# A change to a kernel

A Trainium2 kernel in raw Bass. Each change is traced through the code before it is run; then its result is given, and at the end why.

## The inputs

From the reference program:

~~~python
kernel_name = 'mk_xattn_seq_d2_seqx_r8_ae75f2'
~~~

The reference program's inputs, by name, type and shape:

~~~text
x: float32 [4, 256, 256]
ctx_2048: float32 [4, 256, 256]
mask_1x1xSxS2_fc1: float32 [1, 1, 256, 256]
mask_Bx1xSxS2_ff1: float32 [4, 1, 256, 256]
L0_xattn_ln1_s: float32 [256]
L0_xattn_ln1_b: float32 [256]
L0_xattn_w_qkv: float32 [256, 768]
L0_xattn_b_qkv: float32 [768]
L0_xattn_w_ao: float32 [256, 256]
L0_xattn_b_ao: float32 [256]
L0_xattn_ln2_s: float32 [256]
L0_xattn_ln2_b: float32 [256]
L0_xattn_w_q: float32 [256, 256]
L0_xattn_b_q: float32 [256]
L0_xattn_w_kv: float32 [256, 512]
L0_xattn_b_kv: float32 [512]
L0_xattn_w_co: float32 [256, 256]
L0_xattn_b_co: float32 [256]
L0_xattn_ln3_s: float32 [256]
L0_xattn_ln3_b: float32 [256]
L0_xattn_w1: float32 [256, 1024]
L0_xattn_b1: float32 [1024]
L0_xattn_w2: float32 [1024, 256]
L0_xattn_b2: float32 [256]
L1_xattn_ln1_scale: float32 [256]
L1_xattn_ln1_offset: float32 [256]
L1_xattn_wq1: float32 [256, 2048]
L1_xattn_bq1: float32 [2048]
L1_xattn_wk1: float32 [256, 2048]
L1_xattn_bk1: float32 [2048]
L1_xattn_wv1: float32 [256, 2048]
L1_xattn_bv1: float32 [2048]
L1_xattn_wo1: float32 [2048, 256]
L1_xattn_bo1: float32 [256]
L1_xattn_bias_k1: float32 [1, 1, 16, 128]
L1_xattn_bias_v1: float32 [1, 1, 16, 128]
L1_xattn_ln2_scale: float32 [256]
L1_xattn_ln2_offset: float32 [256]
L1_xattn_wq2: float32 [256, 2048]
L1_xattn_bq2: float32 [2048]
L1_xattn_wk2: float32 [256, 2048]
L1_xattn_bk2: float32 [2048]
L1_xattn_wv2: float32 [256, 2048]
L1_xattn_bv2: float32 [2048]
L1_xattn_wo2: float32 [2048, 256]
L1_xattn_bo2: float32 [256]
L1_xattn_bias_k2: float32 [1, 1, 16, 128]
L1_xattn_bias_v2: float32 [1, 1, 16, 128]
L1_xattn_ln_mlp_scale: float32 [256]
L1_xattn_ln_mlp_offset: float32 [256]
L1_xattn_w_fc1: float32 [256, 1024]
L1_xattn_b_fc1: float32 [1024]
L1_xattn_w_fc2: float32 [1024, 256]
L1_xattn_b_fc2: float32 [256]
~~~

## The kernel

This version passes the check below. Parts that the changes do not touch are left out, as marked.

~~~python
from contextlib import ExitStack
import concourse.bass as bass
import concourse.mybir as mybir
P = 128
B, S, D = 4, 256, 256
TOK = B * S
NT = TOK // P
KD = D // P
QT = S // P
H0, HD0 = 16, 16
H1, HD1 = 16, 128
FF = 1024
NF = FF // P
CH = 512
PAIRS = H1 // 2
PH = 2
STEPS = 2 * B
EPS = 1e-5
MASKED = 10000.0
HG = P // HD0
TURN_LAG, PV_LAG = 3, 4
SP = S + 2
VEC = {}
# ... lines 24 to 31 stand in the diff
ROWS = ("b_ao", "b_co", "b2", "bo1", "bo2", "b_fc2")
def build(nc, x_in, enc_in, mask_self, mask_cross, consts, vec_in, row_in, w_qkv_in, w_ao_in, w_q_in, w_kv_in,
          w_co_in, w1_in, w2_in, wf1_in, wf2_in, wqk_in, wv_in, wo_in, vb_in, out):
# ... lines 35 to 38 left out
    ds = bass.ds
    with ExitStack() as ctx:
        def sb(name, shape, dt=f32):
            return in_turn.enter_context(nc.sbuf_tensor(name, shape, dt))
        def sem(name):
            return ctx.enter_context(nc.semaphore(name))
        in_turn = ctx
        x_acc = sb("x_acc", [P, NT, D])
# ... lines 47 to 55 left out
        neg_half = sb("neg_half", [P, NT])
        zeros = sb("zeros", [P, 1])
        stats = sb("stats", [P, NT, 6])
        mean_var = sb("mean_var", [P, NT, 2])
        var_eps = sb("var_eps", [P, NT])
        rstd = sb("rstd", [P, NT])
        xn = sb("xn", [P, NT, D])
        w_up = sb("w_up", [P, KD, FF])
        w_down = sb("w_down", [P, NF, D])
        hT = sb("hT", [P, KD, TOK])
# ... lines 66 to 77 left out
        first = ExitStack()
# ... lines 79 to 84 left out
        hb = sb("hb", [P, KD, S])
# ... lines 86 to 103 left out
        hTh = sb("hTh", [P, KD, TOK], f32r)
        hTl = sb("hTl", [P, KD, TOK], f32r)
# ... lines 106 to 127 left out
        bank = [ctx.enter_context(nc.psum_tensor(f"bank{i}", [P, CH], f32)) for i in range(8)]
        d_x, d_enc, d_const, d_vec, d_row = sem("d_x"), sem("d_enc"), sem("d_const"), sem("d_vec"), sem("d_row")
        d_m, d_w0, d_up = sem("d_m"), sem("d_w0"), sem("d_up")
        d_up2 = sem("d_up2")
        d_qk = [sem("d_qk0"), sem("d_qk1")]
        d_v, d_o, d_vb, d_out = sem("d_v"), sem("d_o"), sem("d_vb"), sem("d_out")
        init = sem("init")
        enc_mm, enc_ev = sem("enc_mm"), sem("enc_ev")
# ... lines 136 to 142 stand in the diff
            "a_kp", "a_s", "a_t", "a_u", "a_p", "a_rs", "a_pn", "a_tmm", "a_tev", "a_pv", "a_cev"))
        a_qhi, a_khi = sem("a_qhi"), sem("a_khi")
        a_zero = sem("a_zero")
        a_omm, a_x = sem("a_omm"), sem("a_x")
        m_up, m_gelu, m_down, m_x = (sem(n) for n in ("m_up", "m_gelu", "m_down", "m_x"))
        w_qk, w_v, w_o, w_vb, kb = (sem(n) for n in ("w_qk", "w_v", "w_o", "w_vb", "kb"))
        g_mm, g_hi, g_lo = sem("g_mm"), sem("g_hi"), sem("g_lo")
        v_mm, v_t, v_hi, v_lo = sem("v_mm"), sem("v_t"), sem("v_hi"), sem("v_lo")
        s_mm, s_max, s_nm, s_exp, s_rs, s_pn = (sem(n) for n in ("s_mm", "s_max", "s_nm", "s_exp", "s_rs", "s_pn"))
        t_mm, t_hi, t_lo = sem("t_mm"), sem("t_hi"), sem("t_lo")
        pv_mm, c_hi, c_lo = sem("pv_mm"), sem("c_hi"), sem("c_lo")
        o_mm, o_x = sem("o_mm"), sem("o_x")
        PAST = 4
        def start_counts(eng, *signals):
            for signal in signals:
# ... lines 158 to 169 stand in the diff
            return i % 2 == 0
        def group_head(i):
            return (i % 4) // 2
        def held(eng, reg, value):
            if isinstance(value, int):
                return value
            eng.reg_mov(reg, value)
            return reg
        def all_l0(attention):
            def loop(eng):
                attention(0, 0, 0, True, (0, 1))
                with eng.Fori(1, B - 1) as b:
# ... lines 182 to 190 left out
        def _(sp):
            count_reg = sp.alloc_register()
            sp.dma_start(x_acc[:, :, :], x_in.rearrange("(t p) d -> p t d", p=P)).then_inc(d_x, 16)
            sp.dma_start(xn[:, :, :], enc_in.rearrange("(t p) d -> p t d", p=P)).then_inc(d_enc, 16)
# ... lines 195 to 221 left out
            with sp.Fori(1, B) as b:
                count = held(sp, count_reg, b * 2 + 2)
                sp.wait_ge(d_x, 16)
# ... lines 225 to 232 left out
            for j in range(NT // 2):
                sp.wait_ge(m_x, NT // 2 + j + 1)
                sp.dma_start(out[2 * j * P:(2 * j + 2) * P, :].rearrange("(t p) d -> p t d", p=P),
                             x_acc[:, 2 * j:2 * j + 2, :]).then_inc(d_out, 16)
            sp.wait_ge(d_out, 16 * (NT // 2))
        @block.gpsimd
        def _(pool):
            count_reg = pool.alloc_register()
# ... lines 241 to 246 left out
            pool.memset(neg_half[:, :], -0.5).then_inc(init, 1)
# ... lines 248 to 250 left out
            pool.tensor_scalar(bkh[:, :], vec[:, VEC["bias_k"]:VEC["bias_k"] + PH * H1], 1.0, 1.0,
                               ALU.mult, ALU.mult).then_inc(init, 1)
            pool.wait_ge(init, 4)
# ... lines 254 to 267 stand in the diff
                if h % HG == 0:
                    count = held(pool, count_reg, unit + 1)
                else:
                    count = None
                if isinstance(g, int) and g < 4:
                    used = None
                else:
                    used = held(pool, other_reg, g - 3)
                pool.wait_ge(init, 3)
                if count is not None:
                    pool.wait_ge(a_kev, count)
                if used is not None:
                    pool.wait_ge(a_s, used)
                for dst, src in ((kph, kxh), (kpl, kxl)):
                    pool.tensor_scalar(dst[h % 4][:, :], src[:, h // HG, :], head_rows[h % HG],
                                       -float(HD0) ** -0.5, ALU.mult, ALU.mult).then_inc(a_kp, 1)
            def normalise(g, h):
# ... lines 285 to 290 left out
                for t in range(QT):
                    pool.tensor_scalar(pn0[h % 4][:, t, :], p0[h % 2][:, t, :], rsum0[:, h % 4, t:t + 1], 1.0,
                                       ALU.mult, ALU.mult).then_inc(a_pn, 1)
            def attention0(a, kind, b, first, next):
# ... lines 295 to 299 left out
                for s in range(H0):
                    if s + 2 < H0:
                        key_rows(g + s + 2, s + 2, a * 2 + (s + 2) // HG)
                    elif next is not None:
                        key_rows(g + s + 2, s + 2 - H0, a * 2 + 2)
                    if s >= 1:
                        normalise(g + s - 1, s - 1)
                    elif not first:
                        normalise(g - 1, H0 - 1)
                    if s == 5 and next is not None:
                        layer_norm(ln_l0(a + 1, 0))
# ... lines 311 to 323 stand in the diff
                pool.wait_ge(w_qk, n * 4 + 2 * i + 1)
                split_lo(wqk_l[i][:, :, :, :], raw_qk[i][:, :, :, :], wqk_h[i][:, :, :, :], w_qk)
            def v_lo_(n):
                pool.wait_ge(w_v, n * 2 + 1)
                split_lo(wv_l[:, :, :], raw_v[:, :, :], wv_h[:, :, :], w_v)
            def v_bias_(n):
                pool.wait_ge(d_vb, n * 16 + 16)
                pool.wait_ge(v_t, PAST + n * 4)
# ... lines 332 to 342 left out
            def norm(g, s):
# ... lines 344 to 348 left out
                for t in range(QT):
                    pool.tensor_scalar(pn[s % 2][:, t, :], pr[s % 4][:, t, 0:S], rs[:, s % 4, t:t + 1], 1.0,
                                       ALU.mult, ALU.mult).then_inc(s_pn, 1)
            def value_lo(n, j):
                pool.wait_ge(v_hi, n * 4 + j + 1)
                pool.tensor_tensor(vl[:, 2 * j:2 * j + 2, :], vt[j % 2][:, :, :], vh[:, 2 * j:2 * j + 2, :],
                                   ALU.subtract).then_inc(v_lo, 1)
# ... lines 356 to 384 left out
            with pool.Fori(0, PH) as ph:
                n0 = ph * PAIRS
# ... lines 387 to 402 stand in the diff
            start_counts(act, s_exp)
            act.wait_ge(init, 3)
# ... lines 405 to 418 stand in the diff
                act.wait_ge(a_qmm, u + 1)
                act.activation(q0h[:, m, :], bank[7 - m][:, 0:S], ACT.Identity,
                               bias=col(("bq_s", "bq_c")[kind], m), scale=1.0).then_inc(a_qhi, 1)
            def keys(unit, kind):
                u, m = unit
                act.wait_ge(a_kmm, u + 1)
                act.activation(kxh[:, m, :], bank[6 + m][:, 0:S], ACT.Identity,
                               bias=col(("bk_s", "bk_c")[kind], m), scale=1.0).then_inc(a_khi, 1)
            def vals(unit):
                u, m = unit
                act.wait_ge(a_vmm, u + 1)
                for t in range(QT):
                    act.activation(v0[:, t, m * HG:(m + 1) * HG, 0:HD0], bank[7 - m][:, t * P:(t + 1) * P].rearrange(
                        "p (h d) -> p h d", h=HG), ACT.Copy).then_inc(a_vev, 1)
            def context(unit, kind):
                u, m = unit
                act.wait_ge(a_pv, u * HG + HG)
                act.activation(ct0[:, m, :], bank[4 + m][:, 0:S], ACT.Identity,
                               bias=col(("bv_s", "bv_c")[kind], m), scale=1.0).then_inc(a_cev, 1)
            def attention0(a, kind, b, first, next):
# ... lines 439 to 445 stand in the diff
                        act.wait_ge(a_pv, g - 1)
                    act.activation(pt0[h % 2][:, :, :], bank[2 + h % 2][:, :], ACT.Copy).then_inc(a_tev, 1)
# ... lines 448 to 452 left out
                for s in range(H0):
                    if s >= TURN_LAG or not first:
                        pt(g + s - TURN_LAG, (s - TURN_LAG) % H0)
                    act.wait_ge(a_u, (g + s) * 2 + 2)
                    if not (isinstance(g, int) and g + s < 2):
                        act.wait_ge(a_pn, (g + s) * 2 - 2)
                    for t in range(QT):
                        act.activation(p0[s % 2][:, t, :], um[s % 2][:, t, :], ACT.Exp, bias=umin[:, s % 2, t:t + 1],
                                       scale=-1.0, accum_out=psum0[:, s % 4, t:t + 1]).then_inc(a_p, 1)
# ... lines 462 to 475 left out
                    if s == 12:
                        context((a * 2, 0), kind)
                        if next is not None:
                            vals((a * 2 + 2, 0))
                if next is None:
                    for s in range(TURN_LAG):
                        pt(g + H0 + s - TURN_LAG, H0 + s - TURN_LAG)
                    context((a * 2 + 1, 1), kind)
            for j in range(NT // 2):
                act.wait_ge(enc_mm, j + 1)
                for k in range(KD):
# ... lines 487 to 500 stand in the diff
                hh, c = group_head(i), i // 4
                count = held(act, count_reg, PAST + grp + 1)
                act.wait_ge(d_vec, 16)
                act.wait_ge(g_mm, count)
                if group_is_key(i):
                    act.activation(kh[:, hh, 2 * c:2 * c + 2, 0:S], bank[6][:, :].rearrange(
                        "p (b s) -> p b s", b=2), ACT.Identity, bias=col("bk", head), scale=1.0).then_inc(g_hi, 1)
                else:
                    act.activation(qh[:, hh, c * CH:(c + 1) * CH], bank[6][:, :], ACT.Identity,
                                   bias=col("bq", head), scale=1.0).then_inc(g_hi, 1)
            def split_hi(hi, raw, loaded, count, s):
                act.wait_ge(loaded, count)
                act.activation(hi, raw, ACT.Copy).then_inc(s, 1)
            def v_weights(n):
                act.wait_ge(v_mm, PAST + n * 4)
                split_hi(wv_h[:, :, :], raw_v[:, :, :], d_v, n * 16 + 16, w_v)
            def o_weights(n):
                act.wait_ge(o_mm, PAST + n * 4)
                split_hi(wo_h[:, :, :], raw_o[:, :, :], d_o, n * 16 + 16, w_o)
            def qk_weights(n, i, groups_done):
                act.wait_ge(g_mm, PAST + groups_done)
                split_hi(wqk_h[i][:, :, :, :], raw_qk[i][:, :, :, :], d_qk[i], n * 16 + 16, w_qk)
            def value_hi(n, j):
                act.wait_ge(v_t, PAST + n * 4 + j + 1)
                act.activation(vh[:, 2 * j:2 * j + 2, :], vt[j % 2][:, :, :], ACT.Copy).then_inc(v_hi, 1)
            def pt_hi(g, s):
                act.wait_ge(t_mm, PAST + g + 1)
                act.activation(pth[s % 2][:, :, :], bank[4][:, :], ACT.Copy).then_inc(t_hi, 1)
            def ctx_hi(g, s, n):
# ... lines 530 to 533 left out
                act.activation(ch[:, hh, b * S:(b + 1) * S], bank[5][:, 0:S], ACT.Identity,
                               bias=col("bias_v", n * 2 + hh), scale=1.0).then_inc(c_hi, 1)
            def exps(g, s):
                act.wait_ge(s_nm, g + 1)
                for t in range(QT):
                    act.activation(pr[s % 4][:, t, :], bank[2 * (s % 2) + t][:, 0:S + 1], ACT.Exp,
                                   bias=nm[:, s % 4, t:t + 1], scale=float(HD1) ** -0.5,
                                   accum_out=sums[:, s % 4, t:t + 1]).then_inc(s_exp, 1)
            def pair(n, first, last):
                for s in range(STEPS):
# ... lines 544 to 568 left out
                        value_hi(n, 2)
                    if s == 4:
# ... lines 571 to 576 stand in the diff
                qk_weights(n0, 0, n0 * 8)
                act.wait_ge(w_qk, n0 * 4 + 2)
# ... lines 579 to 589 stand in the diff
                with act.Fori(1, PAIRS - 1) as p:
                    pair(n0 + p, False, False)
                n = n0 + (PAIRS - 1)
# ... lines 593 to 595 left out
                pt_hi(g + 6, 0)
                ctx_hi(g + 5, 5, n)
# ... lines 598 to 604 stand in the diff
            count_reg = dve.alloc_register()
# ... lines 606 to 628 stand in the diff
                ln_rows(call)
            def queries(unit, kind):
                u, m = unit
                dve.wait_ge(a_qhi, u + 1)
                dve.scalar_tensor_tensor(out=q0l[:, m, :], in0=bank[7 - m][:, 0:S], scalar=col(("bq_s", "bq_c")[kind], m),
                                         in1=q0h[:, m, :], op0=ALU.add, op1=ALU.subtract).then_inc(a_qev, 1)
            def keys(unit, kind):
                u, m = unit
                dve.wait_ge(a_khi, u + 1)
                dve.scalar_tensor_tensor(out=kxl[:, m, :], in0=bank[6 + m][:, 0:S], scalar=col(("bk_s", "bk_c")[kind], m),
                                         in1=kxh[:, m, :], op0=ALU.add, op1=ALU.subtract).then_inc(a_kev, 1)
            def take_mask(i, a):
                if i > 0:
                    loaded = held(dve, count_reg, i * 16 + 16)
                    used = held(dve, other_reg, a * (2 * H0))
                    dve.wait_ge(d_x, 16)
# ... lines 645 to 652 left out
            def add_out0(a, b):
                dve.wait_ge(a_omm, a + 1)
                xs = x_acc[:, ds(b * QT, QT), :]
                dve.tensor_tensor(xs, xs, bank[7][:, :].rearrange("p (t d) -> p t d", t=QT), ALU.add).then_inc(a_x, 1)
            def row_sums(g, h):
                dve.wait_ge(a_p, g * 2 + 2)
                dve.reciprocal(rsum0[:, h % 4, :], psum0[:, h % 4, :]).then_inc(a_rs, 1)
            def attention0(a, kind, b, first, next):
# ... lines 661 to 667 left out
                for s in range(H0):
                    g = a * H0 + s
# ... lines 670 to 673 left out
                    if s == 10 and next is not None:
                        queries((a * 2 + 2, 0), next[0])
                    if s == 11 and next is not None:
                        keys((a * 2 + 2, 0), next[0])
# ... lines 678 to 685 stand in the diff
                    if used is not None:
                        dve.wait_ge(a_p, used)
                    dve.wait_ge(a_t, count)
# ... lines 689 to 694 stand in the diff
                            dve.wait_ge(d_x, 16)
                            dve.wait_ge(a_x, count)
# ... lines 697 to 702 stand in the diff
                    row_sums(a * H0 + H0 - 1, H0 - 1)
                    add_out0(a, b)
                    dve.wait_ge(a_x, a + 1)
            dve.wait_ge(d_x, 16)
            dve.wait_ge(d_vec, 16)
# ... lines 708 to 723 stand in the diff
                dve.wait_ge(g_hi, n * 8 + (i if turn is None else turn) + 1)
                if group_is_key(i):
                    dve.scalar_tensor_tensor(out=kl[:, hh, 2 * c:2 * c + 2, 0:S],
                                             in0=bank[6][:, :].rearrange("p (b s) -> p b s", b=2),
                                             scalar=col("bk", head), in1=kh[:, hh, 2 * c:2 * c + 2, 0:S],
                                             op0=ALU.add, op1=ALU.subtract).then_inc(g_lo, 1)
                else:
                    dve.scalar_tensor_tensor(out=ql[:, hh, c * CH:(c + 1) * CH], in0=bank[6][:, :],
                                             scalar=col("bq", head), in1=qh[:, hh, c * CH:(c + 1) * CH],
                                             op0=ALU.add, op1=ALU.subtract).then_inc(g_lo, 1)
            def pt_lo(g, s):
                dve.wait_ge(t_hi, g + 1)
                dve.tensor_tensor(ptl[s % 2][:, :, :].rearrange("p t k -> p (t k)"), bank[4][:, :],
                                  pth[s % 2][:, :, :].rearrange("p t k -> p (t k)"), ALU.subtract).then_inc(t_lo, 1)
            def ctx_lo(g, s, n):
                hh, b = s % 2, s // 2
                dve.wait_ge(c_hi, g + 1)
                dve.scalar_tensor_tensor(out=cl[:, hh, b * S:(b + 1) * S], in0=bank[5][:, 0:S],
                                         scalar=col("bias_v", n * 2 + hh), in1=ch[:, hh, b * S:(b + 1) * S],
                                         op0=ALU.add, op1=ALU.subtract).then_inc(c_lo, 1)
            def row_max(g, s):
                dve.wait_ge(s_mm, PAST + g + 1)
# ... lines 746 to 749 left out
                dve.tensor_scalar(nm[:, s % 4, :], mx[:, s % 4, :], -float(HD1) ** -0.5, None,
                                  ALU.mult).then_inc(s_nm, 1)
            def row_recip(g, s):
                dve.wait_ge(s_exp, PAST + g * 2 + 2)
                dve.reciprocal(rs[:, s % 4, :], sums[:, s % 4, :]).then_inc(s_rs, 1)
            def values(n, j):
                dve.wait_ge(w_vb, n + 1)
                dve.wait_ge(v_lo, PAST + n * 4 + j - 1)
                dve.wait_ge(v_mm, PAST + n * 4 + j + 1)
                dve.tensor_tensor(vt[j % 2][:, :, :], bank[7][:, :].rearrange("p (t m) -> p t m", t=2),
                                  v_bias[:, :].unsqueeze(1).to_broadcast([P, 2, 2 * HD1]), ALU.add).then_inc(v_t, 1)
            def add_out(n, j):
                dve.wait_ge(o_mm, PAST + n * 4 + j + 1)
                xs = x_acc[:, 2 * j:2 * j + 2, :]
                dve.tensor_tensor(xs, xs, bank[7][:, :].rearrange("p (t d) -> p t d", t=2),
                                  ALU.add).then_inc(o_x, 1)
            def pair(n, first, last):
                for s in range(STEPS):
# ... lines 768 to 786 left out
                        values(n + 1, s // 2 - 2)
                    elif s in (0, 2, 4) and not first:
# ... lines 789 to 804 stand in the diff
                with dve.Fori(1, PAIRS - 1) as p:
                    pair(n0 + p, False, False)
                n = n0 + (PAIRS - 1)
                pair(n, False, True)
                g = n * STEPS
                row_recip(g + 7, 3)
                ctx_lo(g + 4, 4, n)
# ... lines 812 to 823 stand in the diff
            other_reg = pe.alloc_register()
            start_counts(pe, s_mm, g_mm, v_mm, o_mm, pv_mm, t_mm)
            pe.wait_ge(d_const, 16)
            pe.wait_ge(d_enc, 16)
            def mm3(dst, lh, ll, rh, rl, start, stop):
                pe.matmul(dst, lh, rh, start=start, stop=False)
                pe.matmul(dst, ll, rh, start=False, stop=False)
                return pe.matmul(dst, lh, rl, start=False, stop=stop)
            def transposes(src, j, bk, signal):
                for k in range(KD):
                    for t in range(2):
                        last = pe.transpose(bank[bk][:, k * S + t * P:k * S + (t + 1) * P],
                                            src[:, 2 * j + t, k * P:(k + 1) * P], ident)
                last.then_inc(signal, 1)
            for j in range(NT // 2):
# ... lines 839 to 851 stand in the diff
            def source(kind):
                return ((w_qkv, D, 2 * D, hb), (w_kv, 0, D, encb))[kind]
            def queries(unit, kind):
                u, m = unit
                wq = (w_qkv, w_q)[kind]
                for k in range(KD):
                    last = pe.matmul(bank[7 - m][:, 0:S], wq[:, k, m * P:(m + 1) * P], hb[:, k, :],
                                     start=(k == 0), stop=(k == KD - 1))
                last.then_inc(a_qmm, 1)
            def keys(unit, kind):
                u, m = unit
                w, koff, _, src = source(kind)
# ... lines 864 to 867 left out
            def vals(unit, kind):
                u, m = unit
                w, _, voff, src = source(kind)
# ... lines 871 to 895 left out
            def pv0(a, h):
# ... lines 897 to 902 left out
                at = h * (HD0 + P) - j * HD0
# ... lines 904 to 909 left out
            def out0(a, kind, t):
                if t == 0:
                    pe.wait_ge(a_cev, a * 2 + 2)
                    if not (isinstance(a, int) and a == 0):
                        pe.wait_ge(a_x, a)
# ... lines 915 to 917 left out
                                     (w_ao, w_co)[kind][:, k, :], start=False, stop=(k == KD - 1))
                if t == QT - 1:
# ... lines 920 to 926 stand in the diff
                    pe.wait_ge(a_qev, 1)
                    vals((0, 0), 0)
                for s in range(H0):
                    scores0(a, s)
                    if s >= TURN_LAG:
                        turn0(a * H0 + s - TURN_LAG, s - TURN_LAG)
                    elif not first:
                        turn0(a * H0 + s - TURN_LAG, s - TURN_LAG + H0)
# ... lines 935 to 948 left out
                    if s in (5, 6) and not first:
                        out0(a - 1, before(a, kind, b)[0], s - 5)
# ... lines 951 to 957 stand in the diff
                                pe.wait_ge(a_x, a)
                            queries((a * 2 + 2, 0), next[0])
                        if s == 10:
                            if next[0] == 1:
                                pe.wait_ge(a_encb, a - (B - 2))
                            keys((a * 2 + 2, 0), next[0])
                        if s == 12:
                            pe.wait_ge(a_qev, a * 2 + 3)
                            vals((a * 2 + 2, 0), next[0])
                if next is None:
                    for s in range(H0, H0 + PV_LAG):
                        if s - TURN_LAG < H0:
                            turn0(a * H0 + s - TURN_LAG, s - TURN_LAG)
# ... lines 971 to 973 left out
            pe.wait_ge(d_w0, 5 * 16)
            pe.wait_ge(d_row, 16)
# ... lines 976 to 985 stand in the diff
                            pe.wait_ge(m_gelu, n - 3)
                        for k in range(KD):
# ... lines 988 to 993 stand in the diff
                            pe.wait_ge(m_x, 2 * (2 * m + c) + j - 1)
                        for t in range(2):
                            dst = bank[4 + j][:, t * D:(t + 1) * D]
                            mm_bias(dst, bias_row)
                            for f in range(NF):
                                last = pe.matmul(dst, gelu[:, f, (2 * j + t) * P:(2 * j + t + 1) * P], w_down[:, f, :],
# ... lines 1000 to 1006 stand in the diff
                for k in range(KD):
                    last = mm3(bank[6][:, :], wqk_h[hh][:, w, k, :], wqk_l[hh][:, w, k, :],
                               src_h[:, k, c * CH:(c + 1) * CH], src_l[:, k, c * CH:(c + 1) * CH],
                               k == 0, k == KD - 1)
                last.then_inc(g_mm, 1)
            def scores(g, s):
                hh, b = s % 2, s // 2
                pe.wait_ge(s_exp, PAST + g * 2 - 2)
                for t in range(QT):
                    at = b * S + t * P
                    last = mm3(bank[2 * (s % 2) + t][:, 0:SP], qh[:, hh, at:at + P], ql[:, hh, at:at + P],
                               kh[:, hh, b, :], kl[:, hh, b, :], True, True)
                last.then_inc(s_mm, 1)
            def turn(g, s):
                pe.wait_ge(t_lo, PAST + g)
# ... lines 1022 to 1027 left out
            def pv(g, s, n):
                hh, b = s % 2, s // 2
                pe.wait_ge(t_lo, PAST + g + 1)
                if hh == 0:
                    pe.wait_ge(v_lo, PAST + n * 4 + b + 1)
                pe.wait_ge(c_lo, PAST + g)
# ... lines 1034 to 1038 left out
            def values(n, j, free, count):
                pe.wait_ge(free, PAST + count)
                for t in range(2):
                    at = (2 * j + t) * P
# ... lines 1043 to 1046 left out
            def attn_out(n, j, free, count, bias_row=None):
                context = held(pe, count_reg, PAST + n * STEPS + 2 * j + 2)
                out = held(pe, other_reg, PAST + count)
                pe.wait_ge(d_row, 16)
                pe.wait_ge(free, out)
                pe.wait_ge(c_lo, context)
                for t in range(2):
                    at = (2 * j + t) * P
                    dst = bank[7][:, t * D:(t + 1) * D]
                    if bias_row is not None:
                        mm_bias(dst, bias_row)
                    for hh in range(2):
                        last = mm3(dst, ch[:, hh, at:at + P], cl[:, hh, at:at + P], wo_h[:, hh, :],
                                   wo_l[:, hh, :], bias_row is None and hh == 0, hh == 1)
                last.then_inc(o_mm, 1)
            def pair(n, first, last, bias_row=None):
                for s in range(STEPS):
# ... lines 1064 to 1066 left out
                    if s % 4 <= 1:
                        whole = 4 if first and s == 0 else s + 2 + s % 2
                        pe.wait_ge(g_lo, PAST + n * 8 + whole)
# ... lines 1070 to 1102 left out
                    if s < 4:
                        pe.wait_ge(g_lo, PAST + n * 8 + 4 + s)
                        proj(n, 4 + s)
                    elif not last:
                        if s % 2 == 0:
                            pe.wait_ge(w_qk, n * 4 + s + 2)
                        pe.wait_ge(g_lo, PAST + n * 8 + 4 + s)
                        proj(n + 1, s - 4)
                    if s >= 3:
                        pv(g - 3, s - 3, n)
                    elif not first:
                        pv(g - 3, s + 5, n - 1)
# ... lines 1115 to 1138 stand in the diff
                n = n0 + (PAIRS - 1)
                pair(n, False, True, ph + 3)
                g = n * STEPS
                turn(g + 6, 0)
                pv(g + 5, 5, n)
# ... lines 1144 to 1154 stand in the diff
    from concourse import mybir as _mybir
    from concourse.bass_utils import run_bass_kernel_spmd as _run
    a = {k: _np.ascontiguousarray(v) for k, v in inputs.items()}
    L0 = {k[len("L0_xattn_"):]: v for k, v in a.items() if k.startswith("L0_")}
    L1 = {k[len("L1_xattn_"):]: v for k, v in a.items() if k.startswith("L1_")}
    def cols(v):
        return v.reshape(-1, P).T
    bqkv, bkv = L0["b_qkv"], L0["b_kv"]
    packs = {
# ... lines 1164 to 1175 stand in the diff
    rows_of = _np.arange(P)[:, None] // HD0 == _np.arange(HG)[None]
    consts = _np.concatenate([_np.eye(P), rows_of], axis=1).astype(_np.float32)
    def heads(w):
        return w.reshape(KD, P, H1, HD1).transpose(2, 1, 0, 3)
    wqk = _np.stack([_np.stack([heads(L1[f"wq{i}"]), heads(L1[f"wk{i}"])], axis=2) for i in (1, 2)])
    wqk = wqk.reshape(PH * H1, P, 2 * KD * HD1)
    wv = _np.stack([L1[f"wv{i}"].reshape(KD, P, PAIRS, 2 * HD1).transpose(2, 1, 0, 3) for i in (1, 2)])
    wv = wv.reshape(PH * PAIRS, P, KD * 2 * HD1)
    wo = _np.stack([L1[f"wo{i}"].reshape(PAIRS, 2, HD1, D).transpose(0, 2, 1, 3) for i in (1, 2)])
    wo = wo.reshape(PH * PAIRS, P, 2 * D)
    vb = _np.stack([_np.stack([L1[f"bv{i}"].reshape(PAIRS, 2 * HD1), L1[f"bias_v{i}"].reshape(PAIRS, 2 * HD1)],
# ... lines 1187 to 1205 left out
~~~

## The check

Each version is built for the chip and then run in the instruction-level simulator with its race detector on. The run must end, and the outputs must be finite and agree with the reference within bounds. A version can fail by a data race, a semaphore race, a deadlock, NaN or inf, wrong values, a read of memory that it has not written, or a refusal by the build. The simulator fills memory that was never written with NaN and refuses most reads of bytes that still belong to an earlier tile.

## Change 1, to the kernel above

~~~diff
--- before.py
+++ after.py
@@ -24,8 +24,8 @@
 _at = 0
 for _name, _n in (("ln1_s", 2), ("ln1_b", 2), ("bq_s", 2), ("bk_s", 2), ("bv_s", 2), ("ln2_s", 2), ("ln2_b", 2),
                   ("bq_c", 2), ("bk_c", 2), ("bv_c", 2), ("ln3_s", 2), ("ln3_b", 2), ("b1", 8),
-                  ("lnx_s", 4), ("lnx_b", 4), ("bq", 32), ("bk", 32), ("bias_k", 32), ("bias_v", 32),
-                  ("lnm_s", 2), ("lnm_b", 2), ("b_fc1", 8)):
+                  ("lnx_s", 6), ("lnx_b", 6), ("bq", 32), ("bk", 32), ("bias_k", 32), ("bias_v", 32),
+                  ("b_fc1", 8)):
     VEC[_name] = _at
     _at += _n
 NVEC = _at
@@ -136,7 +136,7 @@
         enc_hi, enc_lo = sem("enc_hi"), sem("enc_lo")
         ln_st, ln_mv, ln_eps, ln_rstd, ln_xn = (sem(n) for n in ("ln_st", "ln_mv", "ln_eps", "ln_rstd", "ln_xn"))
         ln_mm, ln_ev = sem("ln_mm"), sem("ln_ev")
-        hsp = sem("hsp")
+        h_hi, h_lo = sem("h_hi"), sem("h_lo")
         a_encb, a_mask = sem("a_encb"), sem("a_mask")
         a_qmm, a_qev, a_kmm, a_kev, a_vmm, a_vev = (sem(n) for n in ("a_qmm", "a_qev", "a_kmm", "a_kev", "a_vmm", "a_vev"))
         a_kp, a_s, a_t, a_u, a_p, a_rs, a_pn, a_tmm, a_tev, a_pv, a_cev = (sem(n) for n in (
@@ -158,12 +158,11 @@
                 eng.sem_inc(signal, PAST)
         def col(name, i=0):
             return vec[:, ds(VEC[name] + i, 1)]
+        HALF = NT // 2
         def ln_l0(a, b):
-            return (a, 2 * a, QT, 2 * b)
-        LN_MLP0 = (2 * B, 4 * B, NT, 0)
-        def ln_l1(ph):
-            return (2 * B + 1 + ph, 4 * B + NT + ph * NT, NT, 0)
-        LN_MLP1 = (2 * B + 1 + PH, 4 * B + NT * (1 + PH), NT, 0)
+            return (a, 2 * a, QT, 2 * b, 0)
+        def ln_half(k, half):
+            return (2 * B + 2 * k + half, 4 * B + NT * k + HALF * half, HALF, HALF * half, HALF * half)
         def before(a, kind, b):
             return (0, B - 1) if isinstance(a, int) and a == B else (kind, b - 1)
         def group_is_key(i):
@@ -254,14 +253,14 @@
             pool.tensor_tensor(bkl[:, :], vec[:, VEC["bias_k"]:VEC["bias_k"] + PH * H1], bkh[:, :],
                                ALU.subtract).then_inc(init, 1)
             def layer_norm(call):
-                c, t0, n, _ = call
+                c, t0, n, _, at = call
                 count = held(pool, count_reg, t0 + n)
                 pool.wait_ge(init, 3)
                 pool.wait_ge(ln_mv, count)
-                pool.tensor_scalar(var_eps[:, 0:n], mean_var[:, 0:n, 1], 1.0, EPS, ALU.mult,
+                pool.tensor_scalar(var_eps[:, at:at + n], mean_var[:, at:at + n, 1], 1.0, EPS, ALU.mult,
                                    ALU.add).then_inc(ln_eps, 1)
                 pool.wait_ge(ln_eps, c + 1)
-                pool.tensor_tensor(rstd[:, 0:n], var_eps[:, 0:n], neg_half[:, 0:n], ALU.pow).then_inc(ln_rstd, 1)
+                pool.tensor_tensor(rstd[:, at:at + n], var_eps[:, at:at + n], neg_half[:, 0:n], ALU.pow).then_inc(ln_rstd, 1)
             pool.wait_ge(enc_ev, 2 * NT // 2)
             pool.wait_ge(d_const, 16)
             def key_rows(g, h, unit):
@@ -311,13 +310,16 @@
                         if next[0] == 1:
                             pool.wait_ge(a_vmm, a * 2 + 2)
                             pool.tensor_copy(encb[:, :, :], encT[:, :, ds(next[1] * S, S)]).then_inc(a_encb, 1)
+                    if s == 5 and next is None:
+                        layer_norm(ln_half(0, 0))
                 if next is None:
                     normalise(g + H0 - 1, H0 - 1)
             all_l0(attention0)(pool)
+            layer_norm(ln_half(0, 1))
             pool.tensor_scalar(encTh[:, :, :], encT[:, :, :], 1.0, 1.0, ALU.mult, ALU.mult).then_inc(enc_hi, 1)
             pool.wait_ge(enc_hi, 1)
             pool.tensor_tensor(encTl[:, :, :], encT[:, :, :], encTh[:, :, :], ALU.subtract).then_inc(enc_lo, 1)
-            layer_norm(LN_MLP0)
+            layer_norm(ln_half(1, 0))
             def split_lo(lo, raw, hi, s):
                 pool.tensor_tensor(lo, raw, hi, ALU.subtract).then_inc(s, 1)
             def qk_lo(n, i):
@@ -387,16 +389,17 @@
                 v_lo_(n0)
                 v_bias_(n0)
                 qk_lo(n0, 0)
+                layer_norm(ln_half(ph + 1, 1))
                 qk_lo(n0, 1)
                 key_bias(n0, 0, n0 * STEPS)
-                layer_norm(ln_l1(ph))
                 value_lo(n0, 0)
                 value_lo(n0, 1)
                 pair(n0, True, False)
                 with pool.Fori(1, PAIRS - 1) as p:
                     pair(n0 + p, False, False)
                 pair(n0 + (PAIRS - 1), False, True)
-            layer_norm(LN_MLP1)
+                layer_norm(ln_half(ph + 2, 0))
+            layer_norm(ln_half(PH + 1, 1))
         @block.scalar
         def _(act):
             count_reg = act.alloc_register()
@@ -405,14 +408,15 @@
             act.activation(v0[:, :, :, HD0:HD0 + P], zeros[:, 0:1].unsqueeze(2).unsqueeze(3).to_broadcast(
                 [P, QT, H0, P]), ACT.Copy).then_inc(a_zero, 1)
             act.wait_ge(d_vec, 16)
-            def ln_out(call, dst, scale, offset):
-                _, t0, n, _ = call
+            def ln_out(call, dst, banks, scale, offset):
+                _, t0, n, _, at = call
                 for j in range(n // 2):
                     count = held(act, count_reg, t0 // 2 + j + 1)
                     act.wait_ge(d_vec, 16)
                     act.wait_ge(ln_mm, count)
                     for k in range(KD):
-                        act.activation(dst[:, k, 2 * j * P:(2 * j + 2) * P], bank[6 + j % 2][:, k * S:(k + 1) * S],
+                        act.activation(dst[:, k, (at + 2 * j) * P:(at + 2 * j + 2) * P],
+                                       bank[banks[j]][:, k * S:(k + 1) * S],
                                        ACT.Identity, bias=offset(k), scale=scale(k)).then_inc(ln_ev, 1)
             def queries(unit, kind):
                 u, m = unit
@@ -439,7 +443,7 @@
                 g = a * H0
                 def normed(a, kind):
                     names = (("ln1_s", "ln1_b"), ("ln2_s", "ln2_b"))[kind]
-                    ln_out(ln_l0(a, 0), hb, lambda k: col(names[0], k), lambda k: col(names[1], k))
+                    ln_out(ln_l0(a, 0), hb, (6,), lambda k: col(names[0], k), lambda k: col(names[1], k))
                 def pt(g, h):
                     act.wait_ge(a_tmm, g + 1)
                     if not (isinstance(g, int) and g < 2):
@@ -487,14 +491,14 @@
                     act.activation(encT[:, k, 2 * j * P:(2 * j + 2) * P], bank[j % 2][:, k * S:(k + 1) * S],
                                    ACT.Copy).then_inc(enc_ev, 1)
             all_l0(attention0)(act)
-            def mlp(call, m, func, scale, offset, bias):
-                ln_out(call, hT, scale, offset)
+            def mlp(k, m, func, scale, offset, bias):
                 for c in range(TOK // CH):
+                    ln_out(ln_half(k, c), hT, (6, 7), scale, offset)
                     for f in range(NF):
                         act.wait_ge(m_up, (2 * m + c) * NF + f + 1)
                         act.activation(gelu[:, f, :], bank[f % 4][:, :], func, bias=bias(f),
                                        scale=1.0).then_inc(m_gelu, 1)
-            mlp(LN_MLP0, 0, ACT.Gelu_apprx_tanh, lambda k: col("ln3_s", k), lambda k: col("ln3_b", k),
+            mlp(0, 0, ACT.Gelu_apprx_tanh, lambda k: col("ln3_s", k), lambda k: col("ln3_b", k),
                 lambda f: col("b1", f))
             def proj_hi(n, i, turn=None):
                 grp, head = n * 8 + (i if turn is None else turn), n * 2 + group_head(i)
@@ -571,6 +575,13 @@
                         value_hi(n, 3)
                     if s == 6 and not last:
                         value_hi(n + 1, 0)
+            def normed_half(ph, half):
+                call = ln_half(ph + 1, half)
+                ln_out(call, hT, ((2, 3), (0, 1))[half], lambda k: col("lnx_s", ph * 2 + k),
+                       lambda k: col("lnx_b", ph * 2 + k))
+                act.wait_ge(ln_ev, call[1] + HALF)
+                at = slice(half * CH, (half + 1) * CH)
+                act.activation(hTh[:, :, at], hT[:, :, at], ACT.Copy).then_inc(h_hi, 1)
             with act.Fori(0, PH) as ph:
                 n0 = ph * PAIRS
                 v_weights(n0)
@@ -579,11 +590,10 @@
                 qk_weights(n0, 1, n0 * 8)
                 value_hi(n0, 0)
                 proj_hi(n0, 0)
+                normed_half(ph, 0)
                 value_hi(n0, 1)
                 proj_hi(n0, 2, 1)
-                ln_out(ln_l1(ph), hT, lambda k: col("lnx_s", ph * 2 + k), lambda k: col("lnx_b", ph * 2 + k))
-                act.wait_ge(ln_ev, ln_l1(ph)[1] + NT)
-                act.activation(hTh[:, :, :], hT[:, :, :], ACT.Copy).then_inc(hsp, 1)
+                normed_half(ph, 1)
                 proj_hi(n0, 1, 2)
                 proj_hi(n0, 3)
                 pair(n0, True, False)
@@ -598,7 +608,7 @@
                 pt_hi(g + 7, 1)
                 ctx_hi(g + 6, 6, n)
                 ctx_hi(g + 7, 7, n)
-            mlp(LN_MLP1, 1, ACT.Gelu, lambda k: col("lnm_s", k), lambda k: col("lnm_b", k),
+            mlp(PH + 1, 1, ACT.Gelu, lambda k: col("lnx_s", PH * 2 + k), lambda k: col("lnx_b", PH * 2 + k),
                 lambda f: col("b_fc1", f))
         @block.vector
         def _(dve):
@@ -606,23 +616,24 @@
             other_reg = dve.alloc_register()
             start_counts(dve, v_t, c_lo, t_lo, g_lo, o_x)
             def ln_stats(call):
-                c, t0, n, x0 = call
+                c, t0, n, x0, at = call
                 for t in range(n):
-                    dve.bn_stats(stats[:, t, :], x_acc[:, ds(x0 + t, 1), :].rearrange(
+                    dve.bn_stats(stats[:, at + t, :], x_acc[:, ds(x0 + t, 1), :].rearrange(
                         "p a d -> p (a d)")).then_inc(ln_st, 1)
                 for t in range(n):
                     count = held(dve, count_reg, t0 + t + 1)
                     dve.wait_ge(d_x, 16)
                     dve.wait_ge(ln_st, count)
-                    dve.bn_aggr(mean_var[:, t, :], stats[:, t, :]).then_inc(ln_mv, 1)
+                    dve.bn_aggr(mean_var[:, at + t, :], stats[:, at + t, :]).then_inc(ln_mv, 1)
             def ln_rows(call):
-                c, t0, n, x0 = call
+                c, t0, n, x0, at = call
                 dve.wait_ge(ln_rstd, c + 1)
+                if not (isinstance(c, int) and c == 0):
+                    dve.wait_ge(ln_mm, t0 // 2 if n == QT or (isinstance(c, int) and c == 2 * B) else
+                                (t0 - HALF) // 2)
                 for t in range(n):
-                    if t == 0 and not (isinstance(c, int) and c == 0):
-                        dve.wait_ge(ln_mm, t0 // 2)
-                    dve.tensor_scalar(xn[:, t, :], x_acc[:, ds(x0 + t, 1), :].rearrange("p a d -> p (a d)"),
-                                      mean_var[:, t, 0:1], rstd[:, t:t + 1], ALU.subtract,
+                    dve.tensor_scalar(xn[:, at + t, :], x_acc[:, ds(x0 + t, 1), :].rearrange("p a d -> p (a d)"),
+                                      mean_var[:, at + t, 0:1], rstd[:, at + t:at + t + 1], ALU.subtract,
                                       ALU.mult).then_inc(ln_xn, 1)
             def layer_norm(call):
                 ln_stats(call)
@@ -678,8 +689,6 @@
                     dve.wait_ge(a_s, g + 1)
                     dve.tensor_tensor(tm[s % 2][:, :, :].rearrange("p t k -> p (t k)"), bank[s % 2][:, :],
                                       msk[:, :, :].rearrange("p t k -> p (t k)"), ALU.mult).then_inc(a_t, 1)
-                    if s >= 1 or not first:
-                        row_sums(g - 1, (s - 1) % H0)
                     count = held(dve, count_reg, g + 1)
                     used = None if isinstance(g, int) and g < 2 else held(dve, other_reg, g * 2 - 2)
                     dve.wait_ge(a_mask, 2)
@@ -689,6 +698,8 @@
                     for t in range(QT):
                         dve.tensor_tensor_reduce(um[s % 2][:, t, :], tm[s % 2][:, t, :], pen[:, t, :], 1.0,
                                                  3.0e38, ALU.add, ALU.min, umin[:, s % 2, t:t + 1]).then_inc(a_u, 1)
+                    if s >= 1 or not first:
+                        row_sums(g - 1, (s - 1) % H0)
                     if s == 4 and next is not None:
                         if next[0] == 1:
                             count = held(dve, count_reg, a - 2)
@@ -697,6 +708,11 @@
                         ln_stats(ln_l0(a + 1, next[1]))
                     if s == 6 and next is not None:
                         ln_rows(ln_l0(a + 1, next[1]))
+                    if s == 4 and next is None:
+                        dve.wait_ge(a_x, a - 1)
+                        ln_stats(ln_half(0, 0))
+                    if s == 6 and next is None:
+                        ln_rows(ln_half(0, 0))
                     if s == 7 and not first:
                         add_out0(a - 1, before(a, kind, b)[1])
                 if next is None:
@@ -708,16 +724,19 @@
             dve.wait_ge(d_const, 16)
             dve.wait_ge(enc_mm, NT // 2)
             all_l0(attention0)(dve)
-            def mlp(call, m):
-                layer_norm(call)
+            def mlp(k, m):
+                layer_norm(ln_half(k, 1))
                 for c in range(TOK // CH):
+                    if c == 1 and m == 0:
+                        dve.wait_ge(m_x, 2)
+                        layer_norm(ln_half(1, 0))
                     for j in range(2):
                         g = 2 * (2 * m + c) + j
                         dve.wait_ge(m_down, g + 1)
                         xs = x_acc[:, 4 * c + 2 * j:4 * c + 2 * j + 2, :]
                         dve.tensor_tensor(xs, xs, bank[4 + j][:, :].rearrange("p (t d) -> p t d", t=2),
                                           ALU.add).then_inc(m_x, 1)
-            mlp(LN_MLP0, 0)
+            mlp(0, 0)
             dve.wait_ge(m_x, NT // 2)
             def proj_lo(n, i, turn=None):
                 head, hh, c = n * 2 + group_head(i), group_head(i), i // 4
@@ -789,16 +808,20 @@
                         add_out(n - 1, 1 + s // 2)
                     elif s == 6:
                         add_out(n, 0)
+            def split_half(ph, half):
+                dve.wait_ge(h_hi, ph * 2 + half + 1)
+                at = slice(half * CH, (half + 1) * CH)
+                dve.tensor_tensor(hTl[:, :, at], hT[:, :, at], hTh[:, :, at], ALU.subtract).then_inc(h_lo, 1)
             with dve.Fori(0, PH) as ph:
                 n0 = ph * PAIRS
-                ln_stats(ln_l1(ph))
+                ln_stats(ln_half(ph + 1, 1))
                 values(n0, 0)
                 proj_lo(n0, 0)
+                ln_rows(ln_half(ph + 1, 1))
                 values(n0, 1)
+                split_half(ph, 0)
                 proj_lo(n0, 2, 1)
-                ln_rows(ln_l1(ph))
-                dve.wait_ge(hsp, ph * 2 + 1)
-                dve.tensor_tensor(hTl[:, :, :], hT[:, :, :], hTh[:, :, :], ALU.subtract).then_inc(hsp, 1)
+                split_half(ph, 1)
                 proj_lo(n0, 1, 2)
                 proj_lo(n0, 3)
                 pair(n0, True, False)
@@ -812,12 +835,18 @@
                 pt_lo(g + 6, 0)
                 ctx_lo(g + 5, 5, n)
                 pt_lo(g + 7, 1)
+                add_out(n, 1)
                 ctx_lo(g + 6, 6, n)
+                whole = held(dve, count_reg, PAST + n * 4 + 2)
+                dve.wait_ge(d_x, 16)
+                dve.wait_ge(o_x, whole)
+                ln_stats(ln_half(ph + 2, 0))
+                add_out(n, 2)
                 ctx_lo(g + 7, 7, n)
-                for j in range(1, B):
-                    add_out(n, j)
+                ln_rows(ln_half(ph + 2, 0))
+                add_out(n, 3)
                 dve.wait_ge(o_x, PAST + (n0 + PAIRS) * 4)
-            mlp(LN_MLP1, 1)
+            mlp(PH + 1, 1)
         @block.tensor
         def _(pe):
             count_reg = pe.alloc_register()
@@ -839,13 +868,11 @@
                 if j >= 2:
                     pe.wait_ge(enc_ev, 2 * (j - 1))
                 transposes(xn, j, j % 2, enc_mm)
-            def layer_norm(call):
-                _, t0, n, _ = call
+            def layer_norm(call, banks):
+                _, t0, n, _, at = call
                 for j in range(n // 2):
                     pe.wait_ge(ln_xn, t0 + 2 * j + 2)
-                    if j >= 2:
-                        pe.wait_ge(ln_ev, t0 + 2 * j - 2)
-                    transposes(xn, j, 6 + j % 2, ln_mm)
+                    transposes(xn, at // 2 + j, banks[j], ln_mm)
             def mm_bias(dst, r, first=True):
                 pe.matmul(dst, ones[0:1, :], row[0:1, ds(r, 1), :].rearrange("p a d -> p (a d)"),
                           start=first, stop=False)
@@ -920,7 +947,7 @@
                     last.then_inc(a_omm, 1)
             def attention0(a, kind, b, first, next):
                 if first:
-                    layer_norm(ln_l0(0, 0))
+                    layer_norm(ln_l0(0, 0), (6,))
                     pe.wait_ge(ln_ev, 2)
                     queries((0, 0), 0)
                     keys((0, 0), 0)
@@ -951,7 +978,7 @@
                     if next is not None:
                         if s == 7:
                             pe.wait_ge(a_vev, a * 4 + 4)
-                            layer_norm(ln_l0(a + 1, 0))
+                            layer_norm(ln_l0(a + 1, 0), (6,))
                         if s == 9:
                             pe.wait_ge(ln_ev, a * 2 + 4)
                             if not first:
@@ -976,10 +1003,10 @@
             pe.wait_ge(init, 3)
             pe.wait_ge(a_zero, 1)
             all_l0(attention0)(pe)
-            def mlp(call, m, bias_row):
-                layer_norm(call)
-                pe.wait_ge(ln_ev, call[1] + NT)
+            def mlp(k, m, bias_row):
+                layer_norm(ln_half(k, 0), (6, 7))
                 for c in range(TOK // CH):
+                    pe.wait_ge(ln_ev, ln_half(k, c)[1] + HALF)
                     for f in range(NF):
                         n = (2 * m + c) * NF + f
                         if c > 0 or f >= 4:
@@ -988,6 +1015,8 @@
                             last = pe.matmul(bank[f % 4][:, :], w_up[:, k, f * P:(f + 1) * P],
                                              hT[:, k, c * CH:(c + 1) * CH], start=(k == 0), stop=(k == KD - 1))
                         last.then_inc(m_up, 1)
+                    if c == 0:
+                        layer_norm(ln_half(k, 1), (6, 7))
                     pe.wait_ge(m_gelu, (2 * m + c + 1) * NF)
                     for j in range(2):
                         if c > 0:
@@ -1000,7 +1029,8 @@
                                                  start=False, stop=(f == NF - 1))
                         last.then_inc(m_down, 1)
             pe.wait_ge(d_up, 32)
-            mlp(LN_MLP0, 0, 2)
+            pe.wait_ge(a_x, 2 * B)
+            mlp(0, 0, 2)
             def proj(n, i):
                 hh, c, w = group_head(i), i // 4, int(group_is_key(i))
                 src_h, src_l = ((hTh, hTl), (encTh, encTl))[w]
@@ -1115,24 +1145,23 @@
             pe.wait_ge(enc_lo, 1)
             with pe.Fori(0, PH) as ph:
                 n0 = ph * PAIRS
-                pe.wait_ge(ln_ev, ln_l1(ph)[1])
                 pe.wait_ge(w_v, n0 * 2 + 2)
                 values(n0, 0, o_x, n0 * 4)
                 pe.wait_ge(w_qk, n0 * 4 + 2)
                 pe.wait_ge(g_lo, PAST + n0 * 8)
                 proj(n0, 0)
+                layer_norm(ln_half(ph + 1, 0), (2, 3))
                 values(n0, 1, v_t, n0 * 4 + 1)
                 pe.wait_ge(w_qk, n0 * 4 + 4)
                 pe.wait_ge(g_lo, PAST + n0 * 8 + 1)
                 proj(n0, 2)
+                layer_norm(ln_half(ph + 1, 1), (0, 1))
+                pe.wait_ge(h_lo, ph * 2 + 1)
                 pe.wait_ge(g_lo, PAST + n0 * 8 + 2)
-                pe.wait_ge(v_t, PAST + n0 * 4 + 2)
-                layer_norm(ln_l1(ph))
-                pe.wait_ge(hsp, ph * 2 + 2)
-                pe.wait_ge(ln_ev, ln_l1(ph)[1] + NT)
                 proj(n0, 1)
                 pe.wait_ge(g_lo, PAST + n0 * 8 + 3)
                 proj(n0, 3)
+                pe.wait_ge(h_lo, ph * 2 + 2)
                 pair(n0, True, False)
                 with pe.Fori(1, PAIRS - 1) as p:
                     pair(n0 + p, False, False)
@@ -1144,11 +1173,12 @@
                 turn(g + 7, 1)
                 attn_out(n, 1, o_x, n * 4 + 1, ph + 3)
                 pv(g + 6, 6, n)
+                attn_out(n, 2, o_x, n * 4 + 2, ph + 3)
                 pv(g + 7, 7, n)
-                attn_out(n, 2, o_x, n * 4 + 2, ph + 3)
                 attn_out(n, 3, o_x, n * 4 + 3, ph + 3)
             pe.wait_ge(d_up2, 32)
-            mlp(LN_MLP1, 1, 5)
+            pe.wait_ge(o_x, PAST + PH * PAIRS * 4)
+            mlp(PH + 1, 1, 5)
 def kernel(**inputs):
     import numpy as _np
     import concourse.bacc as _bacc
@@ -1164,12 +1194,12 @@
         "ln1_s": L0["ln1_s"], "ln1_b": L0["ln1_b"], "bq_s": bqkv[:D], "bk_s": bqkv[D:2 * D], "bv_s": bqkv[2 * D:],
         "ln2_s": L0["ln2_s"], "ln2_b": L0["ln2_b"], "bq_c": L0["b_q"], "bk_c": bkv[:D], "bv_c": bkv[D:],
         "ln3_s": L0["ln3_s"], "ln3_b": L0["ln3_b"], "b1": L0["b1"],
-        "lnx_s": _np.concatenate([L1["ln1_scale"], L1["ln2_scale"]]),
-        "lnx_b": _np.concatenate([L1["ln1_offset"], L1["ln2_offset"]]),
+        "lnx_s": _np.concatenate([L1["ln1_scale"], L1["ln2_scale"], L1["ln_mlp_scale"]]),
+        "lnx_b": _np.concatenate([L1["ln1_offset"], L1["ln2_offset"], L1["ln_mlp_offset"]]),
         "bq": _np.concatenate([L1["bq1"], L1["bq2"]]), "bk": _np.concatenate([L1["bk1"], L1["bk2"]]),
         "bias_k": _np.concatenate([L1["bias_k1"].reshape(-1), L1["bias_k2"].reshape(-1)]),
         "bias_v": _np.concatenate([L1["bias_v1"].reshape(-1), L1["bias_v2"].reshape(-1)]),
-        "lnm_s": L1["ln_mlp_scale"], "lnm_b": L1["ln_mlp_offset"], "b_fc1": L1["b_fc1"],
+        "b_fc1": L1["b_fc1"],
     }
     vec = _np.concatenate([cols(packs[k]) for k in VEC], axis=1)
     row = _np.stack([L0["b_ao"], L0["b_co"], L0["b2"], L1["bo1"], L1["bo2"], L1["b_fc2"]])[None]
~~~

### Trace

1. Hunks in order.
 - VEC: `lnx_s`/`lnx_b` widen from 4 to 6, `lnm_*` leaves. `hsp` becomes `h_hi`, `h_lo`.
 - `ln_half(k, half)` = (8+2k+half, 16+8k+4·half, 4, 4·half, 4·half); `ln_l0` gains at=0.
 - Pool: `var_eps`, `rstd`, `mean_var` are sliced by `at`; the calls are reordered.
 - ACT: `ln_out` takes a bank list; `mlp` evacuates per half; `normed_half` uses banks 2,3 then 0,1.
 - DVE: `stats`, `mean_var`, `xn` by `at`; new `ln_mm` wait; `row_sums` after the `um` reduce; half norms early; `split_half`; phase tail interleaved.
 - PE: `layer_norm(call, banks)`; new `a_x` and `o_x` waits; loop waits on `ln_ev`, `v_t`, `hsp` removed; tail swaps `attn_out(n, 2)` and `pv(g + 7, 7, n)`.
 - Host packs follow VEC.

2. VEC: removed 2+2 columns, added 2+2, so NVEC is unchanged. The `lnx` pack is three 256-vectors, giving 6 columns; reads `ph * 2 + k` reach 3, and `PH * 2 + k` gives 4 and 5. Matches.

3. Call order, since all LN semaphores count calls. DVE: (0,0) in the last attention, (0,1), (1,0) at `c == 1 and m == 0`, then ph=0: (1,1), (2,0); ph=1: (2,1), (3,0); then (3,1). Pool issues the same sequence. PE: (0,0),(0,1) in the first mlp; (1,0),(1,1); (2,0),(2,1); (3,0),(3,1). ACT is the same. The t0 values 16,20,...,44 are contiguous, so `ln_st`, `ln_mv`, `ln_xn` agree; `ln_mm` rises by 2 per call and `ln_ev` by 4, matching t0//2 and t0.

4. Can `ln_rows` overwrite `xn` before PE has transposed it? (0,0): waits `ln_mm` 8, all eight layer-0 calls. (0,1), t0=20: 8; xn[4:8] last served the encoder, whose `enc_mm` DVE waited for. (1,0), t0=24: 10, which is exactly (0,0) finished. (1,1): 12, (0,1) finished. (2,0), t0=32: 14, (1,0) finished. Each wait covers the last reader of its own half.

5. `mean_var`/`rstd` reuse: `bn_aggr` for (1,0) writes rows 0..3; Pool's reader for (0,0) ended before `ln_rstd` 9, for which DVE waited. Pool's rewrite of `rstd[0:4]` waits on `ln_mv` 28, which DVE increments behind its older reads on a FIFO queue with in-order execution. Closed by those counts.

6. Last attention, a=7. Tiles 0..3 are final after `add_out0` of a=5, making `a_x` 6, which `dve.wait_ge(a_x, a - 1)` requires. The later adds of a=6 and a=7 touch tiles 4..7. Pool at s=5 first runs `normalise` of head 4, needing `row_sums` of head 4, which DVE issues at s=5; then the norm. DVE at s=6 waits `ln_rstd` 9. DVE's earlier s=6 work needs scores 6, whose `key_rows` Pool issued at s=4. No cycle.

7. Moved `row_sums`: does the later place lock the pipeline? At step s the `um` reduce waits `a_p` ≥ 2g-2, exponentials through g-2. Exponential g-2 needs `a_pn` only through g-4, hence `row_sums` g-4, issued at step g-3. `row_sums(g-1)` needs exponential g-1, which needs pn through g-3, hence `row_sums` g-3 from step g-2. All are earlier DVE work. The moved call stands after the waits on `count` and `used`, so both survive until their waits. `take_mask`'s `a_u` wait asks for old `um` reduces, all earlier DVE work.

8. First mlp. Since (0,0) rows are ready early, could PE transpose into bank 7 while `add_out0(7)` reads it? `pe.wait_ge(a_x, 2 * B)` is 8, past that add, and the context and values evacuations precede the output matmul feeding it. PE waits `ln_ev` 20, runs 8 up matmul groups, then transposes half 1 into 6,7: both were evacuated at 20. ACT is still in gelu on banks 0..3, so no bank meets. The c=1 gelu writes wait on `m_up` 9 and later, issued after the c=0 down matmuls. DVE `m_x` 2 gates (1,0) statistics on tiles 0..3; PE's c=1 down needs only `m_x` 1 and 2, already given.

9. Loop start. The removed `ln_ev` wait guarded banks 6 and 7: in mlp c=1 PE already waited `ln_ev` 24, and in phase 1 `values` waits `o_x` PAST+32 while `proj` waits `g_lo`. Transposes into 2,3: phase 0 follows `m_gelu` 16; phase 1 follows `attn_out(n, 3)`, whose `c_lo` for all eight steps descends from the finished exponentials.
 - Run at ph=0. PE: values 0, key proj 0, transposes (1,0) on `ln_xn` 28 (already met), values 1, proj 2, transposes (1,1) on `ln_xn` 32.
 - DVE gives 32 in `ln_rows`, before `values(n0, 1)`; it waits `ln_rstd` 12 from Pool, which needs `ln_mv` 32 from the opening `ln_stats` and `qk_lo(n0, 0)`. Nothing there needs later DVE work.
 - ACT's `normed_half(ph, 0)` waits `ln_mm` 13,14 and `ln_ev` 28, then raises `h_hi` 1; DVE `split_half` follows to `h_lo` 1. No circle.

10. Does `proj` read hTh/hTl too soon? Groups 0 and 2 are keys from encTh. Groups 1 and 3 have c=0, columns 0..511, so `h_lo` ≥ 1 suffices; groups 5 and 7 come in `pair`, after `h_lo` ≥ 2. The removed `v_t` wait for n0*4+2: DVE's `values(n0, 1)` precedes `split_half(ph, 0)`, so `h_lo` 1 implies it, whatever the left-out lines of `pair` ask. Scores reuse banks 0..3 after `h_lo` 2, which follows `h_hi` 2 and hence `ln_ev` 32: all reads done.

11. Phase 1 overwrites hT and hTh. ACT waits `ln_mm` 17, from PE after its `h_lo` 2 wait and after all earlier projections. The hTl writer waits `h_hi` 3, which follows from that. Ordered.

12. Phase tail. PE `attn_out(n, 1)` needs `c_lo` through context 3 and `o_x` +1; DVE `add_out(n, 1)` takes it. `pv(g+6)` then feeds `ctx_lo(g+6)`. `attn_out(n, 2)` needs contexts 4,5 and `o_x` +2, both earlier on DVE. `o_x` +2 also gates statistics of tiles 0..3; `whole` has a wait between register write and use. `add_out(n, 2)` then gets `o_mm` +3 before PE blocks in `pv(g+7)`. `ln_rows` needs Pool after its pair, which awaits nothing later. `attn_out(n, 3)` gets `o_x` +3 and all contexts. Done without a cycle.

13. Final mlp: `o_x` PAST+64 frees bank 7; bank 6's last `proj_lo` precedes it on DVE. Statistics for (3,1) follow the same full `o_x` count. The hT reader `split_half` is behind `h_lo` 4. Engines stay legal: Pool touches SBUF only.

14. Weighing: no fault found. The riskiest access is the transposes into score banks 0..3, closed by `pe.wait_ge(h_lo, ph * 2 + 2)` afterwards and by the `c_lo` wait of `attn_out` before. The residue is in left-out lines. The forecast is a pass.

Verdict before the run: it passes the check (chance of passing: 88 in 100).

### Result

The version deadlocked.

~~~text
DeadlockException: Deadlock detected!
simulate(): machine quiescent with 50 timeline(s) still parked — deadlock:
  core 0 I-1315: parked on SemWait { wait: SyncWait { sync_type: semaphore, id: 121, ant_name: Some("ln_mv"), wait_mode: sem_ge_imm, wait_value: Some(28), wait_reg: None }, receive_overhead_ns: 35 }
  core 0 I-2983: parked on SemWait { wait: SyncWait { sync_type: semaphore, id: 125, ant_name: Some("ln_mm"), wait_mode: sem_ge_imm, wait_value: Some(11), wait_reg: None }, receive_overhead_ns: 8 }
  core 0 I-5400: parked on SemWait { wait: SyncWait { sync_type: semaphore, id: 155, ant_name: Some("m_down"), wait_mode: sem_ge_imm, wait_value: Some(1), wait_reg: None }, receive_overhead_ns: 7 }
[cut]
~~~

## Trying a fix

Pool waits for `ln_mv` 28, ACT for `ln_mm` 11 and DVE for `m_down` 1; PE's line is cut. In the PE `mlp`, the change's new parameter `k` is rebound by `for k in range(KD)`, ending at 1. So `layer_norm(ln_half(k, 1), (6, 7))` becomes call (1,1), t0 28, and waits for `ln_xn` 30; DVE has given 24. The missing transposes hold ACT at 11, the missing down matmuls hold DVE before the (1,0) statistics, and those hold Pool. The c=1 `ln_ev` wait asks for 32 instead of 24; in the last mlp both waits are too low. The block number must survive the loop. Renaming the loop variable mends all later uses at once; ACT's and DVE's `mlp` never rebind `k`.

~~~diff
--- before.py
+++ after.py
@@ -1012,7 +1012,7 @@
                         if c > 0 or f >= 4:
                             pe.wait_ge(m_gelu, n - 3)
-                        for k in range(KD):
-                            last = pe.matmul(bank[f % 4][:, :], w_up[:, k, f * P:(f + 1) * P],
-                                             hT[:, k, c * CH:(c + 1) * CH], start=(k == 0), stop=(k == KD - 1))
+                        for d in range(KD):
+                            last = pe.matmul(bank[f % 4][:, :], w_up[:, d, f * P:(f + 1) * P],
+                                             hT[:, d, c * CH:(c + 1) * CH], start=(d == 0), stop=(d == KD - 1))
                         last.then_inc(m_up, 1)
                     if c == 0:
~~~

With `k` kept, PE waits for `ln_xn` 22 and 24, both given, transposes half 1, and waits for `ln_ev` 24 at c=1. The last mlp gets 46 and 48, then 48. The operands and accumulation flags of the up matmuls stay the same, and no count or space is added. The risk is a second fault in the phase loop or its tail, which the first run never reached; the printed counts there close, but left-out lines of `pair` remain unseen. Chance of passing: 84 in 100.

The patched version passed the check.

The run confirms that keeping `k` ends the deadlock and that the phase loop and the last `mlp` then pass too; the patched version was not run on a chip. It cures the fault: the up matmuls are the same, no wait is added, and no overlap or part of the change is given up. The too-low waits of the last `mlp` are mended by the same rename, though no run showed them alone. The code shows no other place to mend.

## Why change 1 failed

By Python's scoping rule, which the code shows at work, a `for` variable rebinds a parameter of the same name in the same function. Before the change, PE's parameter was `call`, which no loop reused, and its transposes and `ln_ev` wait came ahead of the matmul loops.

A chip would hang too: the emitted waits form the cycle, and the Trainium skill, on its page "Debugging Trainium Hangs", gives an unsatisfiable set of semaphore waits as a cause of hangs.

The trace in hindsight. Step 3 went wrong first: it lists PE's calls as "(0,0),(0,1) in the first mlp" from the source text, assuming that `k` still held the argument. Step 8 repeats it with "then transposes half 1" and never computes the `ln_xn` value for that call. Evaluating `ln_half(k, 1)` after the printed matmul indexed by `k` would have exposed it.

Step 9's "already met" rests on an `mlp` that never finishes. Its claim that in `mlp` c=1 PE "already waited `ln_ev` 24" is also false, since that wait reads the rebound `k` as well.

Step 13 misses the same rebinding in the last `mlp`. There `ln_half(1, 1)` replaces `ln_half(3, 1)`, t0 28 instead of 44, so the waits would be met too early and the transposes would lose their order against `ln_rows`. The failing run never got there. The patched version has neither fault.

Step 14 places what risk is left in the left-out lines, but the rebinding and both uses of `k` after it stand in printed lines.

To carry over. When a change gives a builder function a parameter and uses it after an inner Python loop, check whether that loop rebinds the same name, and compute each later semaphore target from the rebound value.
